# A change to a kernel

A Trainium2 kernel in raw Bass. Each change is traced through the code before it is run; then its result is given, and at the end why.

## The kernel

This version passes the check below. Parts that the changes do not touch are left out, as marked.

~~~python
from contextlib import ExitStack
import concourse.bass as bass
from concourse import mybir
F32 = mybir.dt.float32
F32R = mybir.dt.float32r
I32 = mybir.dt.int32
ALU = mybir.AluOpType
ACT = mybir.ActivationFunctionType
P = 128
EPS = 1e-5
LOW = -40.0
HIGH = 40.0
T = 256
NT = T // P
# ... lines 15 to 21 stand in the diff
    NS = a_log.shape[0]
    HID = w1.shape[1]
    KD, ET, KH = DIM // P, DI // P, HID // P
    CHUNKS = BATCH * SEQ // T
    PER_SEQ = SEQ // T
    CB = BATCH * SEQ // TB
    HALO = TAPS - 1
# ... lines 29 to 31 left out
    ROW_B, ROW_C, ROW_DT = 0, 32, 64
    assert DIM == 2 * P and DI == 4 * P and NT == 2 and NS % 2 == 0 and CHUNKS % 2 == 0 and CHUNKS >= 4
    x_rows = x.rearrange("b (c n p) d -> p (b c) n d", p=P, n=NT)
    x1_rows = x1_dram.rearrange("b (c n p) d -> p (b c) n d", p=P, n=NT)
    x1_rows_b = x1_dram.rearrange("b (c n p) d -> p (b c) n d", p=P, n=NTB)
    out_rows = out.rearrange("b (c n p) d -> p (b c) n d", p=P, n=NTB)
    with ExitStack() as ctx:
        def sb(name, shape, dt=F32, where=ctx):
            return where.enter_context(nc.sbuf_tensor(name, shape, dt))
        def sem(name):
            return ctx.enter_context(nc.semaphore(name))
        ident = sb("ident", [P, P])
# ... lines 44 to 51 left out
        a_only = ctx.enter_context(ExitStack())
# ... lines 53 to 57 left out
        xn = sb("xn", [P, NT, DIM], where=a_only)
        xnT = sb("xnT", [P, KD, T], where=a_only)
        xp = sb("xp", [P, ET, HALO + T], where=a_only)
# ... lines 61 to 66 left out
        neg_a = sb("neg_a", [P, NS], where=a_only)
        keep = sb("keep", [P, CHUNKS + 1], where=a_only)
        keep_next = sb("keep_next", [P, 2], where=a_only)
        bn = sb("bn", [P, NT, 6], where=a_only)
        mv = sb("mv", [P, NT, 2], where=a_only)
        log_var = sb("log_var", [P, NT], where=a_only)
        rstd = sb("rstd", [P, NT], where=a_only)
        sig = sb("sig", [P, ET, T], where=a_only)
        xc = sb("xc", [P, ET, T], where=a_only)
        ssm = sb("ssm", [P, 2, T], where=a_only)
# ... lines 77 to 87 stand in the diff
        gT = gsig[:].rearrange("p n d -> p (n d)").rearrange("p (e t) -> p e t", t=T)
# ... lines 89 to 96 stand in the diff
        a_only.close()
        xb = sb("xb", [P, 2, NTB, DIM])
        bn_b = sb("bn_b", [P, NTB, 6])
# ... lines 100 to 106 left out
        with ExitStack() as whole_only:
            whole = {name: sb(f"{name}_whole", shape, where=whole_only) for name, shape in row_shapes.items()}
        high, low = {}, {}
        for name, shape in row_shapes.items():
            high[name] = sb(f"{name}_high", shape, F32R)
            low[name] = sb(f"{name}_low", shape, F32R)
        silu_b = sb("silu_b", [P, 2, TB])
# ... lines 114 to 124 stand in the diff
        a_ready = sem("a_ready")
        diag_ready = sem("diag_ready")
        x_in = sem("x_in")
# ... lines 128 to 132 left out
        front_full = sem("front_full")
        front_taken = sem("front_taken")
# ... lines 135 to 142 left out
        decay_ready = sem("decay_ready")
        ub_ready = sem("ub_ready")
        scan_done = sem("scan_done")
        carry_ready = sem("carry_ready")
# ... lines 147 to 154 stand in the diff
        g_turned = sem("g_turned")
        gT_ready = sem("gT_ready")
        y_out_full = sem("y_out_full")
        xres_in = sem("xres_in")
        x1_ready = sem("x1_ready")
        x1_out = sem("x1_out")
        def after(eng, s, value):
            if not (isinstance(value, int) and value <= 0):
# ... lines 163 to 180 stand in the diff
            after(eng, front_taken, front_job(c, k) + 1)
        def bodies(norm, front, scan, post, start, eng):
            def body(c, par, has_norm, has_front, has_post):
                def between(n):
                    if has_post:
                        post(c - 1, 1 - par, n)
                    if has_front:
                        front(c + 1, 1 - par, n)
                    if has_norm:
                        norm(c + 2, par, n)
                scan(c, par, between, has_front)
            for n in range(NS):
                norm(0, 0, n)
            for n in range(NS):
                front(0, 0, n)
            start()
            for n in range(NS):
# ... lines 198 to 206 stand in the diff
            for n in steps:
                post(CHUNKS - 1, 1, n)
        def sigmoid(dst, src, ready, value, step, base, act):
            after(act, ready, value)
            nc.scalar.activation(dst, src, ACT.Exp, scale=-1.0).then_inc(step, 1)
# ... lines 212 to 214 left out
            nc.scalar.activation(dst, dst, ACT.Exp, scale=-1.0).then_inc(step, 1)
# ... lines 216 to 254 left out
        def split_turn(c, d):
            return d if isinstance(c, int) and c == 0 else split_job(c - 1, S_T + d)
        def wide_slot(par, k):
            return (KD + SJOBS * par + k) % WIDE
        def wide_turn_slot(par, d):
            return wide_slot(1 - par, S_T + d)
        def pass_a_over(eng):
            eng.wait_ge(x1_out, 16 * CHUNKS)
            eng.wait_ge(carry_ready, NS * CHUNKS)
        def on_flag(eng, pass_b):
            eng.wait_ge(flag_ready, 1)
            value = eng.value_load(flag[0:1, 0:1])
            with eng.If(value == 0):
                pass_b(True)
            with eng.Else():
                pass_b(False)
        def ring_job(c, k):
            if isinstance(c, int) and c == CB - 1 and k >= J_H2:
# ... lines 273 to 286 left out
        def _(sp):
            def both(first, first_value, second, second_value):
                values = [v if isinstance(v, int) else sp.snap(v) for v in (first_value, second_value)]
                if not (isinstance(first_value, int) and isinstance(second_value, int)):
                    sp.wait_ge(setup, 7)
                after(sp, first, values[0])
                after(sp, second, values[1])
            def load_x(c, par):
                both(xn_ready, c - 1, x_in, 16 * c)
                sp.dma_start(x_sb[:, par:par + 1], x_rows[:, bass.ds(c, 1)]).then_inc(x_in, 16)
            load_x(0, 0)
            sp.dma_start(w_in_sb[:], w_in.rearrange("(k p) n -> p k n", p=P)).then_inc(weights_in, 16)
            sp.dma_start(conv_w_sb[:], conv_w.rearrange("(e p) o k -> p e (o k)", p=P)).then_inc(weights_in, 16)
            for dst, src in ((conv_b_sb, conv_b), (w_dt_sb, w_dt), (b_dt_sb, b_dt), (d_sb, d_skip)):
                sp.dma_start(dst[:], src).then_inc(weights_in, 16)
            sp.dma_start(neg_a[:], a_log.rearrange("(o n) -> o n", o=1).to_broadcast([P, NS])).then_inc(weights_in, 16)
            sp.dma_start(w_out_sb[:], w_out.rearrange("(k p) n -> p k n", p=P)).then_inc(weights_in, 16)
            sp.wait_ge(setup, 7)
            w_x_rows = w_x.rearrange("(k p) n -> p k n", p=P)
            sp.dma_start(w_x_sb[:, :, ROW_B:ROW_B + NS], w_x_rows[:, :, 0:NS]).then_inc(weights_in, 16)
# ... lines 307 to 345 stand in the diff
                    load_b(c + 1, 1 - par)
                both(out_ready, c + 1, out_stored, 16 * c)
                sp.dma_start(out_rows[:, bass.ds(c, 1)], out_sb[:, par:par + 1]).then_inc(out_stored, 16)
            def pass_b(exact):
                bodies_b(sp, body)
                sp.wait_ge(out_stored, 16 * CB)
            on_flag(sp, pass_b)
        @block.gpsimd
        def _(pool):
            nc.gpsimd.memset(w_x_sb[:], 0.0).then_inc(setup, 1)
            nc.gpsimd.memset(ident[:], 1.0).then_inc(setup, 1)
            nc.gpsimd.memset(eps[:], EPS).then_inc(setup, 1)
# ... lines 358 to 364 stand in the diff
            nc.gpsimd.memset(keep[:, 0:CHUNKS:PER_SEQ], 0.0).then_inc(setup, 1)
            pool.wait_ge(setup, 9)
# ... lines 367 to 391 stand in the diff
                    nc.gpsimd.tensor_tensor(g[:], g[:], gsig[:], ALU.mult).then_inc(g_ready, 1)
            bodies(lambda c, par, n: None, front, scan, post, lambda: None, pool)
            last_post(post)
# ... lines 395 to 401 left out
        def _(act):
            nc.scalar.preload_act_table_set("natural_log_exp_and_others")
            act.wait_ge(setup, 9)
            def after_setup(s, value):
                value = value if isinstance(value, int) else act.snap(value)
                act.wait_ge(setup, 9)
                after(act, s, value)
            def take_front(c, k, dst, src):
                act.wait_ge(front_full, front_job(c, k) + 1)
                nc.scalar.activation(dst, src, ACT.Copy).then_inc(front_taken, 1)
# ... lines 412 to 421 stand in the diff
                    nc.scalar.activation(log_var[:], mv[:, :, 1], ACT.Ln, bias=eps[:, 0:1]).then_inc(logvar_done, 1)
                    act.wait_ge(logvar_done, c + 1)
                    nc.scalar.activation(rstd[:], log_var[:], ACT.Exp, scale=-0.5).then_inc(rstd_ready, 1)
# ... lines 425 to 433 stand in the diff
                    after(act, keep_ready, c)
                    nc.scalar.activation(xp[:, :, 0:HALO], xp[:, :, T:T + HALO], ACT.Copy,
                                         scale=goes_on).then_inc(halo_ready, 1)
                    act.wait_ge(halo_ready, c + 1)
                if n in ACT_AT["xp"]:
                    j = ACT_AT["xp"].index(n)
                    take_front(c, F_XP + j, xp[:, 2 * j:2 * j + 2, HALO:], front_bank(F_XP + j).rearrange("p (e t) -> p e t", e=2))
                if n in ACT_AT["conv"]:
                    j = ACT_AT["conv"].index(n)
                    act.wait_ge(front_full, front_job(c, F_CONV + j) + 1)
# ... lines 444 to 446 left out
                    last.then_inc(front_taken, 1)
# ... lines 448 to 451 left out
                if n == ACT_AT["z"]:
                    after(act, g_turned, 2 * (c - 1))
                    act.wait_ge(front_full, front_job(c, F_DT) + 1)
                    for e in range(ET):
                        last = nc.scalar.activation(z[:, e], front_bank(F_DT)[:, 0:T], ACT.Identity, scale=w_dt_sb[:, e:e + 1], bias=b_dt_sb[:, e:e + 1])
                    last.then_inc(front_taken, 1)
                if n == ACT_AT["soft"]:
                    act.wait_ge(zmin_ready, c + 1)
                    nc.scalar.activation(soft[:], soft[:], ACT.Exp).then_inc(soft_step, 1)
                    act.wait_ge(soft_step, 2 * c + 1)
                    nc.scalar.activation(soft[:], soft[:], ACT.Ln, bias=1.0).then_inc(soft_step, 1)
                if n == ACT_AT["c"]:
# ... lines 464 to 471 stand in the diff
                if n in ACT_AT["gT"]:
                    j = ACT_AT["gT"].index(n)
                    act.wait_ge(g_turned, 2 * c + j + 1)
                    nc.scalar.activation(gT[:, 2 * j:2 * j + 2], post_bank.rearrange("p (e t) -> p e t", e=2), ACT.Copy).then_inc(gT_ready, 1)
            def rstd_of(c):
# ... lines 477 to 479 left out
                nc.scalar.activation(rstd_b[:], log_var_b[:], ACT.Exp, scale=-0.5).then_inc(rstd_b_ready, 1)
            def scan(c, par, between, more):
                if isinstance(c, int) and c == 0:
                    act.wait_ge(diag_ready, 1)
                act.wait_ge(dt_ready, c + 1)
# ... lines 485 to 496 stand in the diff
            bodies(norm, front, scan, post, lambda: None, act)
            last_post(post)
            act.wait_ge(mlp_weights_in, 16 * 10)
            def take(job, dst, func, scale, done):
                bank, place, of_bank = job
                act.wait_ge(ring_full, place + 1)
                nc.scalar.activation(dst, ring[bank], func, scale=scale).then_inc(ring_taken[bank], 1)
# ... lines 504 to 514 left out
            def high_gated(c, par, o):
                row = split_job(c, o)
                act.wait_ge(wide_ready, row + 1)
                nc.scalar.activation(high["act1"][:, o], wide[:, wide_slot(par, o)], ACT.Copy).then_inc(high_ready, 1)
            def pass_b(exact):
                def body(c, par, more):
                    for o in range(KH):
                        if not exact:
                            after(act, gated_ready, KH * c + o - 1)
                        elif o >= 2:
                            act.wait_ge(wide_ready, split_job(c, o - 2) + 1)
                        take(ring_job(c, J_L1 + 2 * o), silu_b[:, o % 2], ACT.Silu, scales[:, 0, o:o + 1], silu_b_ready)
                        if exact and o >= 1:
                            high_gated(c, par, o - 1)
                    if exact:
                        high_gated(c, par, KH - 1)
                    for o in range(KH):
                        if more and o == 2:
                            rstd_of(c + 1)
                        if exact:
                            take_wide(ring_job(c, J_H1 + o), split_job(c, S_H1 + o), wide_slot(par, S_H1 + o), ACT.Gelu, scales[:, 2, o:o + 1])
                        else:
                            take(ring_job(c, J_H1 + o), whole["act2"][:, o], ACT.Gelu, scales[:, 2, o:o + 1], hidden1_ready)
                    if more:
                        turned_rows(c + 1, 1 - par, exact)
                    for o in range(KH):
                        if exact:
                            slot = wide_slot(par, S_H2 + o - (0 if more else KD))
                            take_wide(ring_job(c, J_H2 + o), split_job(c, S_H2 + o), slot, ACT.Gelu, scales[:, 3, o:o + 1])
                        else:
                            take(ring_job(c, J_H2 + o), whole["act1"][:, o], ACT.Gelu, scales[:, 3, o:o + 1], hidden2_ready)
                if exact:
                    nc.scalar.activation(rounded["w1"][:], full["w1"][:], ACT.Copy).then_inc(rounded_act, 1)
# ... lines 548 to 552 left out
        def _(dve):
            dve.wait_ge(setup, 9)
# ... lines 555 to 563 left out
            def norm(c, par, n):
                if n == DVE_AT["stats"]:
# ... lines 566 to 569 left out
                    dve.wait_ge(setup, 9)
# ... lines 571 to 582 left out
            def front(c, par, n):
                if n == DVE_AT["low"]:
                    wait_taken(dve, c, F_CONV + 1)
                    nc.vector.tensor_scalar(xc[:], xc[:], LOW, None, ALU.max).then_inc(low_ready, 1)
                if n == DVE_AT["silu"]:
                    dve.wait_ge(silu_step, 3 * c + 3)
                    nc.vector.tensor_tensor(xc[:], xc[:], sig[:], ALU.mult).then_inc(xc_ready, 1)
                if n == DVE_AT["z"]:
                    wait_taken(dve, c, F_DT)
                    nc.vector.tensor_scalar(soft[:], z[:], HIGH, None, ALU.min).then_inc(zmin_ready, 1)
                if n == DVE_AT["dt"]:
                    dve.wait_ge(soft_step, 2 * c + 2)
                    nc.vector.tensor_tensor(dt[:, par], z[:], soft[:], ALU.max).then_inc(dt_ready, 1)
            def post(c, par, n):
                if n == DVE_AT["gate_low"]:
                    for q in range(NT):
                        dve.wait_ge(y_added[q], NS * (c + 1))
                    nc.vector.tensor_scalar(g[:], acc[:, par], LOW, None, ALU.max).then_inc(gm_ready, 1)
# ... lines 601 to 609 stand in the diff
                    last = nc.vector.bn_stats(bn_b[:, q], xb[:, par, q])
                last.then_inc(bn_b_done, 1)
                dve.wait_ge(setup, 9)
# ... lines 613 to 616 left out
            def normalize_b(c, par):
                dve.wait_ge(rstd_b_ready, c + 1)
                for q in range(NTB):
                    last = nc.vector.tensor_scalar(xn_b[:, q], xb[:, par, q], mv_b[:, q, 0:1], rstd_b[:, q:q + 1],
                                                   ALU.subtract, ALU.mult)
                last.then_inc(xn_b_ready, 1)
# ... lines 623 to 633 stand in the diff
                        if n == 0:
# ... lines 635 to 641 stand in the diff
                    if n + 1 < NS:
                        recur(n + 1)
                    add_y(n)
                    between(n)
                    if last_body(c) and n == B_FIRST["stats"]:
# ... lines 647 to 649 left out
                    if isinstance(c, int) and c == 1 and n == 1:
                        dve.wait_ge(count_ready, 1)
                        nc.vector.tensor_copy(flag[:], post_bank[0:1, 0:1]).then_inc(flag_ready, 1)
# ... lines 653 to 658 left out
            def look_at_weights(step):
                if step == 0:
                    dve.wait_ge(mlp_weights_in, 16 * 10)
                    nc.vector.tensor_tensor(low_bits, pieces[0], pieces[1], ALU.bitwise_or).then_inc(flag_step, 1)
                    nc.vector.memset(ones[:], 1.0).then_inc(flag_step, 1)
# ... lines 664 to 670 left out
                elif step == last_or + 1:
                    nc.vector.tensor_scalar(low_bits, low_bits, LOW_MASK, None, ALU.bitwise_and).then_inc(flag_step, 1)
                elif step == last_or + 2:
# ... lines 674 to 679 stand in the diff
                bank, place, of_bank = ring_job(c, J_L1 + 2 * o + 1)
                dve.wait_ge(silu_b_ready, KH * c + o + 1)
                dve.wait_ge(ring_full, place + 1)
                if exact:
                    row = split_job(c, o)
                    after(dve, rows_split, row - WIDE + 1)
# ... lines 686 to 688 left out
                nc.vector.scalar_tensor_tensor(out=dst, in0=ring[bank], scalar=scales[:, 1, o:o + 1], in1=silu_b[:, o % 2],
                                               op0=ALU.mult, op1=ALU.mult).then_inc(ring_taken[bank], 1)
# ... lines 691 to 706 left out
            def pass_b(exact):
                def body(c, par, more):
                    for o in range(KH):
                        gate(c, par, o, exact)
                        if exact and o >= 1:
                            low_gated(c, par, o - 1)
                    if exact:
                        low_gated(c, par, KH - 1)
                    if more:
                        stats_b(c + 1, 1 - par)
                    for o in range(KH):
                        if more and o == 3:
                            normalize_b(c + 1, 1 - par)
                        if exact:
                            split("act2", o, split_job(c, S_H1 + o), wide_slot(par, S_H1 + o))
                    if exact:
                        if more:
                            split_turned(c + 1, 1 - par)
                        for o in range(KH):
                            split("act1", o, split_job(c, S_H2 + o), wide_slot(par, S_H2 + o - (0 if more else KD)))
                    for j in range(NTB // 2):
                        bank, place, of_bank = ring_job(c, J_OUT + j)
                        dve.wait_ge(ring_full, place + 1)
                        nc.vector.tensor_tensor(prod_b[:, 2 * j:2 * j + 2], ring[bank].rearrange("p (n d) -> p n d", n=2),
                                                s3_row[:].rearrange("p (o d) -> p o d", o=1).to_broadcast([P, 2, DIM]),
                                                ALU.mult).then_inc(ring_taken[bank], 1)
                        dve.wait_ge(ring_taken[bank], of_bank + 1)
                    after(dve, out_stored, 16 * (c - 1))
                    nc.vector.tensor_tensor(out_sb[:, par], prod_b[:], xb[:, par], ALU.add).then_inc(out_ready, 1)
# ... lines 736 to 743 left out
                bodies_b(dve, body)
            on_flag(dve, pass_b)
        @block.tensor
        def _(pe):
            pe.wait_ge(setup, 9)
            def select(row):
# ... lines 750 to 756 stand in the diff
                            last = nc.tensor.transpose(front_bank(F_XN)[:, d * T + q * P:d * T + (q + 1) * P], xn[:, q, d * P:(d + 1) * P], ident[:])
                    last.then_inc(front_full, 1)
                    if isinstance(c, int) and c == 0:
                        pe.wait_ge(weights_in, 16 * 11)
                if n == PE_AT["next_xp"] and not first_norm(c):
# ... lines 762 to 768 stand in the diff
                        last = nc.tensor.matmul(front_bank(F_XP + j)[:, i * T:(i + 1) * T], w_in_sb[:, d, e * P:(e + 1) * P], xnT[:, d],
                                                start=(d == 0), stop=(d == KD - 1))
                last.then_inc(front_full, 1)
            def convolve(c, j, i):
# ... lines 773 to 780 stand in the diff
                                            start=(tap == 0), stop=(tap == TAPS - 1))
                if i == 1:
                    last.then_inc(front_full, 1)
            def front(c, par, n):
                if n == PE_AT["xp"]:
                    if first_norm(c):
                        wait_taken(pe, c, F_XN)
                        project(c, 0)
                    project(c, 1)
                for j in range(2):
                    for i in range(2):
                        if n == PE_AT["conv"][j][i]:
                            convolve(c, j, i)
                if n == PE_AT["ssm"]:
                    front_work(c, par, F_SSM)
                if n == PE_AT["dt"]:
                    front_work(c, par, F_DT)
                if n == PE_AT["c"]:
                    front_work(c, par, F_C)
                if n in PE_AT["acc"]:
# ... lines 801 to 813 stand in the diff
                        last = nc.tensor.transpose(bank[:, q * P:(q + 1) * P], ssm[:, par, q * P:(q + 1) * P], ident[:])
                else:
                    q = job - F_ACC
                    for d in range(KD):
                        nc.tensor.matmul(bank, xnT[:, d, q * P:(q + 1) * P], w_in_sb[:, d, DI:2 * DI], start=(d == 0), stop=False)
                    for e in range(ET):
                        last = nc.tensor.matmul(bank[:, e * P:(e + 1) * P], xc[:, e, q * P:(q + 1) * P], d_diag[:, e],
                                                start=False, stop=(e == ET - 1))
                last.then_inc(front_full, 1)
            def post(c, par, n):
# ... lines 824 to 835 left out
                if n in PE_AT["out"]:
                    q = PE_AT["out"].index(n)
                    if q == 0:
                        pe.wait_ge(gT_ready, 2 * (c + 1))
                    for e in range(ET):
                        last = nc.tensor.matmul(post_bank[:, q * DIM:(q + 1) * DIM], gT[:, e, q * P:(q + 1) * P], w_out_sb[:, e],
# ... lines 842 to 852 stand in the diff
                return ring[bank]
            def turn_rows(c):
                pe.wait_ge(xn_b_ready, c + 1)
                for d in range(KD):
                    bank = free(turn_job(c, d))
                    for q in range(NTB):
# ... lines 859 to 880 stand in the diff
                        turn_rows(0)
# ... lines 882 to 891 stand in the diff
                def weights_of(name):
                    return rounded[name] if exact else full[name]
                def parts_of(name):
                    return (high[name], low[name]) if exact else (whole[name],)
# ... lines 896 to 915 left out
                def body(c, par, more):
# ... lines 917 to 956 left out
                pe.wait_ge(x1_ready, CHUNKS)
# ... lines 958 to 961 left out
def kernel(**inputs):
# ... lines 963 to 966 left out
    def turn(w):
# ... lines 968 to 970 left out
    arrays = {
        "x": a["attn_x"], "w_in": turn(a["attn_W_in"]), "conv_w": a["attn_conv_w"], "conv_b": columns(a["attn_conv_b"]),
        "w_x": turn(a["attn_W_x"]), "w_dt": columns(a["attn_W_dt"]), "b_dt": columns(a["attn_b_dt"]),
        "a_log": a["attn_A_log"], "d_skip": columns(a["attn_D"]), "w_out": turn(a["attn_W_out"]),
        "w1": turn(a["ffn_w1_w"]), "s1": columns(a["ffn_w1_s"]), "w2": turn(a["ffn_w2_w"]), "s2": columns(a["ffn_w2_s"]),
        "h1": turn(a["ffn_h1_w"]), "t1": columns(a["ffn_h1_s"]), "h2": turn(a["ffn_h2_w"]), "t2": columns(a["ffn_h2_s"]),
        "w3": turn(a["ffn_w3_w"]), "s3": a["ffn_w3_s"],
# ... lines 978 to 985 stand in the diff
~~~

## The check

Each version is built for the chip and then run in the instruction-level simulator with its race detector on. The run must end, and the outputs must be finite and agree with the reference within bounds. A version can fail by a data race, a semaphore race, a deadlock, NaN or inf, wrong values, a read of memory that it has not written, or a refusal by the build. The simulator fills memory that was never written with NaN and refuses most reads of bytes that still belong to an earlier tile. The race detector takes semaphore waits and drains, with what follows from them, as order. Queue order serves between TensorE's matmuls and transposes, except in the row-tile case below; on another engine it does not order a compute instruction's write after an earlier compute instruction's read, whatever the distance. It also counts as data races, when nothing orders them, two engines on one PSUM bank and 32-partition quadrant, reads included; two matmuls from different row tiles of one tiling mode into one bank and quadrant; and two Pool instructions in which different Q7 cores both read or both write the same 16 partitions, the cores being counted from each operand's start partition. A wait on an engine's compute instruction covers its earlier compute instructions. Most reads of SBUF or PSUM bytes last written under another tensor's name are refused, padding included.

## Change 1, to the kernel above

~~~diff
--- before.py
+++ after.py
@@ -15,7 +15,7 @@
 TB = 512
 NTB = TB // P
 def program(nc, x, w_in, conv_w, conv_b, w_x, w_dt, b_dt, a_log, d_skip, w_out,
-            w1, s1, w2, s2, h1, t1, h2, t2, w3, s3, x1_dram, out):
+            w1, s1, w2, s2, h1, t1, h2, t2, w3, s3, b_dram, x1_dram, out):
     BATCH, SEQ, DIM = x.shape
     DI = w_out.shape[0]
     TAPS = conv_w.shape[-1]
@@ -77,11 +77,13 @@
         c_tok = sb("c_tok", [P, 2, NT, NS], where=a_only)
         dt = sb("dt", [P, 2, ET, T], where=a_only)
         u = sb("u", [P, 2, ET, T], where=a_only)
-        b_row = sb("b_row", [P, 2, 2, T], where=a_only)
-        ub = sb("ub", [P, 2, ET, 1 + T], where=a_only)
-        decay = sb("decay", [P, 2, ET, 1 + T], where=a_only)
-        h = sb("h", [P, 2, ET, 1 + T], where=a_only)
+        b_row = sb("b_row", [P, NS, T], where=a_only)
+        ub = sb("ub", [P, 2, ET, T], where=a_only)
+        h = sb("h", [P, 2, ET, T], where=a_only)
         carry = sb("carry", [P, NS, ET], where=a_only)
+        a_dt = sb("a_dt", [P, 2, NS, ET], where=a_only)
+        enter = sb("enter", [P, NS, ET], where=a_only)
+        b_u = sb("b_u", [P, NS, ET], where=a_only)
         acc = sb("acc", [P, 2, NT, DI], where=a_only)
         gsig = sb("gsig", [P, NT, DI], where=a_only)
         g = sb("g", [P, NT, DI], where=a_only)
@@ -89,8 +91,8 @@
         z = g[:].rearrange("p n d -> p (n d)").rearrange("p (e t) -> p e t", t=T)
         soft = sig
         low_bits = gsig[:].rearrange("p n d -> p (n d)").bitcast(I32)
-        x_res = sb("x_res", [P, 2, NT, DIM], where=a_only)
-        x1_sb = sb("x1_sb", [P, 2, NT, DIM], where=a_only)
+        x_res = sb("x_res", [P, NT, DIM], where=a_only)
+        x1_sb = sb("x1_sb", [P, NT, DIM], where=a_only)
         low_found = sb("low_found", [P, 1], I32, where=a_only)
         not_exact = sb("not_exact", [P, 1], where=a_only)
         ones = sb("ones", [P, 1], where=a_only)
@@ -114,11 +116,11 @@
         prod_b = sb("prod_b", [P, NTB, DIM])
         out_sb = sb("out_sb", [P, 2, NTB, DIM])
         banks = ctx.enter_context(nc.psum_tensor("banks", [P, 8, 512], F32))
-        turned = [[banks[:, NT * s + n, :] for n in range(NT)] for s in range(2)]
-        front_banks = [banks[:, 4 + n, :] for n in range(2)]
-        post_bank = banks[:, 6, :]
-        pair_bank = banks[:, 7, :]
-        ring = [banks[:, (4 + n) % 8, :] for n in range(6)]
+        decay = [banks[:, 2 * s:2 * s + 2, :].rearrange("p b f -> p (b f)") for s in range(2)]
+        turned = [banks[:, 4 + n, :] for n in range(NT)]
+        the_front_bank = banks[:, 6, :]
+        post_bank = banks[:, 7, :]
+        ring = [banks[:, n, :] for n in (6, 0, 1, 2, 3, 4)]
         weights_in = sem("weights_in")
         mlp_weights_in = sem("mlp_weights_in")
         setup = sem("setup")
@@ -147,8 +149,13 @@
         keep_ready = sem("keep_ready")
         turn_full = [sem(f"turn_full{n}") for n in range(NT)]
         y_added = [sem(f"y_added{n}") for n in range(NT)]
-        pair_full = sem("pair_full")
-        pair_taken = sem("pair_taken")
+        b_written = sem("b_written")
+        b_in = [sem(f"b_in{half}") for half in range(2)]
+        decay_clear = sem("decay_clear")
+        a_dt_mul = sem("a_dt_mul")
+        a_dt_ready = sem("a_dt_ready")
+        b_u_ready = sem("b_u_ready")
+        enter_ready = sem("enter_ready")
         gm_ready = sem("gm_ready")
         gate_step = sem("gate_step")
         g_ready = sem("g_ready")
@@ -163,18 +170,20 @@
                 eng.wait_ge(s, value)
         FJ = 10
         F_XN, F_XP, F_CONV, F_SSM, F_DT, F_C, F_ACC = 0, 1, 3, 5, 6, 7, 8
-        DVE_AT = dict(stats=3, normalize=11, low=5, silu=7, z=10, dt=12, gate_low=0, x1=14)
-        ACT_AT = dict(rstd=12, xn=0, xp=(2, 3), conv=(6, 7), silu=8, ssm=10, soft=13, c=12, acc=(14, 15), gate=5, gT=(8, 10), z=12)
-        PE_AT = dict(xn=13, next_xp=15, xp=0, conv=((1, 2), (3, 4)), ssm=8, dt=9, c=9, acc=(11, 12), gT=(6, 7), out=(10, 14))
-        POOL_AT = dict(u=15, gate=6)
-        B_FIRST = dict(stats=3, rstd=8, normalize=7, turn=10)
-        PAIRS = NS // 2
+        DVE_AT = dict(stats=3, normalize=11, low=5, silu=7, z=9, dt=11, gate_low=0, x1=14)
+        ACT_AT = dict(rstd=12, xn=15, xp=(1, 2), conv=(4, 6), silu=8, ssm=10, soft=12, c=12, acc=(13, 14), gate=5, gT=(8, 10), z=11)
+        PE_AT = dict(xn=13, next_xp=15, xp=0, conv=((1, 2), (3, 4)), ssm=8, dt=9, c=10, acc=(11, 12), gT=(6, 7), out=(10, 14))
+        POOL_AT = dict(u=14, gate=6)
+        B_FIRST = dict(stats=3, rstd=8, normalize=7, turn=NS - 1)
+        HALF = NS // 2
+        def decay_rows(n):
+            return decay[n % 2].rearrange("p (e t) -> p e t", t=T)
         def first_norm(c):
             return isinstance(c, int) and c < 2
         def last_body(c):
             return isinstance(c, int) and c == CHUNKS - 1
         def front_bank(k):
-            return front_banks[k % 2]
+            return the_front_bank
         def front_job(c, k):
             return FJ * c + k
         def wait_taken(eng, c, k):
@@ -198,9 +207,8 @@
                 norm(1, 1, n)
             body(0, 0, True, True, False)
             body(1, 1, True, True, True)
-            with eng.Fori(1, CHUNKS // 2 - 1) as pair:
-                body(2 * pair, 0, True, True, True)
-                body(2 * pair + 1, 1, True, True, True)
+            for c in range(2, CHUNKS - 2):
+                body(c, c % 2, True, True, True)
             body(CHUNKS - 2, 0, False, True, True)
             body(CHUNKS - 1, 1, False, False, True)
         def last_post(post, steps=range(NS)):
@@ -307,39 +315,47 @@
             sp.dma_start(w_x_sb[:, :, ROW_C:ROW_C + NS], w_x_rows[:, :, NS:2 * NS]).then_inc(weights_in, 16)
             with nc.allow_non_contiguous_dma(reason="the one column of dt, once"):
                 sp.dma_start(w_x_sb[:, :, ROW_DT:ROW_DT + 1], w_x_rows[:, :, 2 * NS:]).then_inc(weights_in, 16)
-            def load_res(c, par):
-                both(x1_ready, c - 1, xres_in, 16 * c)
-                sp.dma_start(x_res[:, par:par + 1], x_rows[:, bass.ds(c, 1)]).then_inc(xres_in, 16)
-            def store_x1(c, par):
-                both(x1_ready, c + 1, x1_out, 16 * c)
-                sp.dma_start(x1_rows[:, bass.ds(c, 1)], x1_sb[:, par:par + 1]).then_inc(x1_out, 16)
+            def load_res(c):
+                after(sp, x1_ready, c)
+                sp.dma_start(x_res[:], x_rows[:, c]).then_inc(xres_in, 16)
+            def store_x1(c):
+                sp.wait_ge(x1_ready, c + 1)
+                sp.dma_start(x1_rows[:, c], x1_sb[:]).then_inc(x1_out, 16)
+            def write_b(c, par):
+                sp.wait_ge(front_taken, front_job(c, F_SSM) + 1)
+                sp.dma_start(b_dram[c], ssm[ROW_B:ROW_B + NS, par]).then_inc(b_written, 16)
+            def read_b(c, half):
+                sp.wait_ge(b_written, 16 * (c + 1))
+                after(sp, ub_ready, 2 * (NS * (c - 1) + HALF * (half + 1)))
+                rows = slice(HALF * half, HALF * (half + 1))
+                sp.dma_start(b_row[:, rows], b_dram[c:c + 1, rows].to_broadcast([P, HALF, T])).then_inc(b_in[half], 16)
             load_x(1, 1)
-            load_res(0, 0)
-            load_res(1, 1)
+            load_res(0)
+            write_b(0, 0)
+            read_b(0, 0)
             for dst, src in ((full["w1"], w1), (full["w2"], w2), (full["h1"], h1), (full["h2"], h2), (full["w3"], w3)):
                 sp.dma_start(dst[:], src.rearrange("(k p) n -> p k n", p=P)).then_inc(mlp_weights_in, 16)
             for k, s in enumerate((s1, s2, t1, t2)):
                 sp.dma_start(scales[:, k], s).then_inc(mlp_weights_in, 16)
             sp.dma_start(s3_row[:], s3.rearrange("(o n) -> o n", o=1).to_broadcast([P, DIM])).then_inc(mlp_weights_in, 16)
-            load_x(2, 0)
-            load_x(3, 1)
-            with sp.Fori(1, CHUNKS // 2 - 1) as pair:
-                for k in range(2):
-                    c = 2 * pair + k
-                    load_x(c + 2, k)
-                    store_x1(c - 2, k)
-                    load_res(c, k)
-            for c in (CHUNKS - 2, CHUNKS - 1):
-                store_x1(c - 2, c % 2)
-                load_res(c, c % 2)
             def load_b(c, par):
                 both(out_ready, c - 1, xb_in, 16 * c)
                 sp.dma_start(xb[:, par:par + 1], x1_rows_b[:, bass.ds(c, 1)]).then_inc(xb_in, 16)
-            sp.wait_ge(front_full, FJ * CHUNKS)
-            sp.wait_ge(x1_out, 16 * (TB // T))
-            load_b(0, 0)
-            for c in (CHUNKS - 2, CHUNKS - 1):
-                store_x1(c, c % 2)
+            for c in range(CHUNKS):
+                read_b(c, 1)
+                if c + 2 < CHUNKS:
+                    load_x(c + 2, c % 2)
+                if c + 1 < CHUNKS:
+                    write_b(c + 1, 1 - c % 2)
+                    read_b(c + 1, 0)
+                else:
+                    sp.wait_ge(front_full, FJ * CHUNKS)
+                    sp.wait_ge(x1_out, 16 * (TB // T))
+                    load_b(0, 0)
+                if c >= 1:
+                    store_x1(c - 1)
+                    load_res(c)
+            store_x1(CHUNKS - 1)
             pass_a_over(sp)
             def body(c, par, more):
                 if more:
@@ -358,7 +374,7 @@
             nc.gpsimd.memset(keep[:], 1.0).then_inc(setup, 1)
             nc.gpsimd.memset(carry[:], 0.0).then_inc(setup, 1)
             nc.gpsimd.memset(xp[:], 0.0).then_inc(setup, 1)
-            nc.gpsimd.memset(decay[:, :, :, 0:1], 0.0).then_inc(setup, 1)
+            nc.gpsimd.memset(ones[:], 1.0).then_inc(setup, 1)
             pool.wait_ge(setup, 7)
             nc.gpsimd.affine_select(out=ident[:], in_=ident[:], compare_op=ALU.is_equal, fill=0.0, base=0,
                                     pattern=[[-1, P]], channel_multiplier=1).then_inc(setup, 1)
@@ -367,25 +383,41 @@
             def front(c, par, n):
                 if n == POOL_AT["u"]:
                     pool.wait_ge(dt_ready, c + 1)
+                    nc.gpsimd.tensor_tensor(a_dt[:, par], dt[:, par, :, 0].rearrange("p (o e) -> p o e", o=1).to_broadcast([P, NS, ET]),
+                                            neg_a[:].rearrange("p (n o) -> p n o", o=1).to_broadcast([P, NS, ET]),
+                                            ALU.mult).then_inc(a_dt_mul, 1)
                     nc.gpsimd.tensor_tensor(u[:, par], dt[:, par], xc[:], ALU.mult).then_inc(u_ready, 1)
+            def carry_out(c, par, n):
+                pool.wait_ge(scan_done, NS * c + n + 1)
+                pool.wait_ge(keep_ready, c + 1)
+                after(pool, enter_ready, 2 * c + n // HALF + 1)
+                nc.gpsimd.tensor_tensor(carry[:, n, :], h[:, n % 2, :, T - 1],
+                                        keep_next[:, par:par + 1].to_broadcast([P, ET]), ALU.mult).then_inc(carry_ready, 1)
+            def enter_half(c, par, half):
+                rows = slice(HALF * half, HALF * (half + 1))
+                pool.wait_ge(b_in[half], 16 * (c + 1))
+                after(pool, ub_ready, 2 * (NS * (c - 1) + HALF * (half + 1)))
+                nc.gpsimd.tensor_tensor(b_u[:, rows], u[:, par, :, 0].rearrange("p (o e) -> p o e", o=1).to_broadcast([P, HALF, ET]),
+                                        b_row[:, rows, 0:1].to_broadcast([P, HALF, ET]), ALU.mult).then_inc(b_u_ready, 1)
+                pool.wait_ge(a_dt_ready, c + 1)
+                after(pool, carry_ready, NS * (c - 1) + HALF * (half + 1))
+                nc.gpsimd.tensor_tensor(enter[:, rows], a_dt[:, par, rows], carry[:, rows], ALU.mult).then_inc(enter_ready, 1)
+                pool.wait_ge(b_u_ready, 2 * c + half + 1)
+                pool.wait_ge(enter_ready, 2 * c + half + 1)
             def scan(c, par, between, more):
                 pool.wait_ge(u_ready, c + 1)
-                pool.wait_ge(keep_ready, c + 1)
-                def carry_out(n):
-                    pool.wait_ge(scan_done, NS * c + n + 1)
-                    nc.gpsimd.tensor_tensor(carry[:, n, :], h[:, n % 2, :, T],
-                                            keep_next[:, par:par + 1].to_broadcast([P, ET]), ALU.mult).then_inc(carry_ready, 1)
                 for n in range(NS):
-                    if n % 2 == 0:
-                        pool.wait_ge(pair_taken, PAIRS * c + n // 2 + 1)
+                    if n % HALF == 0:
+                        enter_half(c, par, n // HALF)
                     after(pool, scan_done, NS * c + n - 1)
-                    nc.gpsimd.tensor_tensor(ub[:, n % 2, :, 1:], u[:, par],
-                                            b_row[:, (n // 2) % 2, n % 2:n % 2 + 1, :].to_broadcast([P, ET, T]),
+                    nc.gpsimd.tensor_tensor(ub[:, n % 2, :, 0], b_u[:, n], enter[:, n], ALU.add).then_inc(ub_ready, 1)
+                    nc.gpsimd.tensor_tensor(ub[:, n % 2, :, 1:], u[:, par, :, 1:], b_row[:, n:n + 1, 1:].to_broadcast([P, ET, T - 1]),
                                             ALU.mult).then_inc(ub_ready, 1)
                     if n >= 1:
-                        carry_out(n - 1)
+                        carry_out(c, par, n - 1)
+                    elif c >= 1:
+                        carry_out(c - 1, 1 - par, NS - 1)
                     between(n)
-                carry_out(NS - 1)
             def post(c, par, n):
                 if n == POOL_AT["gate"]:
                     pool.wait_ge(gate_step, 3 * c + 3)
@@ -412,10 +444,6 @@
             def take_acc(c, par, q):
                 after(act, gm_ready, c - 1)
                 take_front(c, F_ACC + q, acc[:, par, q], front_bank(F_ACC + q))
-            def take_pair(c, k):
-                act.wait_ge(pair_full, PAIRS * c + k + 1)
-                after(act, ub_ready, NS * c + 2 * k - 2)
-                nc.scalar.activation(b_row[:, k % 2], pair_bank.rearrange("p (n t) -> p n t", n=2), ACT.Copy).then_inc(pair_taken, 1)
             def norm(c, par, n):
                 if n == ACT_AT["rstd"]:
                     act.wait_ge(stats_ready, c + 1)
@@ -425,9 +453,9 @@
                     if isinstance(c, int) and c == 0:
                         act.wait_ge(weights_in, 16 * 11)
                         nc.scalar.activation(neg_a[:], neg_a[:], ACT.Exp).then_inc(a_ready, 1)
-            def front(c, par, n):
                 if n == ACT_AT["xn"]:
                     take_front(c, F_XN, xnT[:].rearrange("p k t -> p (k t)"), front_bank(F_XN))
+            def front(c, par, n):
                 if n == ACT_AT["xp"][0]:
                     act.wait_ge(front_full, front_job(c, F_XP) + 1)
                     goes_on = keep[:, 0:1] if isinstance(c, int) and c == 0 else keep_next[:, 1 - par:2 - par]
@@ -464,8 +492,9 @@
                     take_front(c, F_C, c_tok[:, par], front_bank(F_C)[:, 0:NT * P].rearrange("p (n r) -> p n r", n=NT)[:, :, ROW_C:ROW_C + NS])
                 if n in ACT_AT["acc"]:
                     take_acc(c, par, ACT_AT["acc"].index(n))
-                if n == 15:
-                    take_pair(c, 0)
+                if n == NS - 1:
+                    act.wait_ge(a_dt_mul, c + 1)
+                    nc.scalar.activation(a_dt[:, par], a_dt[:, par], ACT.Exp).then_inc(a_dt_ready, 1)
             def post(c, par, n):
                 if n == ACT_AT["gate"]:
                     sigmoid(gsig[:], g[:], gm_ready, c + 1, gate_step, 3 * c, act)
@@ -485,12 +514,8 @@
                 after_setup(carry_ready, NS * (c - 1))
                 nc.scalar.activation(keep_next[:, par:par + 1], keep[:, bass.ds(c + 1, 1)], ACT.Copy).then_inc(keep_ready, 1)
                 for n in range(NS):
-                    if n % 2 == 1:
-                        take_pair(c, (n + 1) // 2) if n < NS - 1 else None
                     after(act, scan_done, NS * c + n - 1)
-                    after(act, carry_ready, NS * (c - 1) + n + 1)
-                    nc.scalar.activation(ub[:, n % 2, :, 0], carry[:, n, :], ACT.Copy)
-                    nc.scalar.activation(decay[:, n % 2, :, 1:], dt[:, par], ACT.Exp, scale=neg_a[:, n:n + 1]).then_inc(decay_ready, 1)
+                    nc.scalar.activation(decay_rows(n)[:, :, 1:], dt[:, par, :, 1:], ACT.Exp, scale=neg_a[:, n:n + 1]).then_inc(decay_ready, 1)
                     between(n)
                     if last_body(c) and n == B_FIRST["rstd"]:
                         rstd_of(0)
@@ -601,9 +626,9 @@
                 if n == DVE_AT["x1"]:
                     dve.wait_ge(y_out_full, c + 1)
                     dve.wait_ge(xres_in, 16 * (c + 1))
-                    after(dve, x1_out, 16 * (c - 1))
-                    nc.vector.tensor_tensor(x1_sb[:, par].rearrange("p n d -> p (n d)"), post_bank,
-                                            x_res[:, par].rearrange("p n d -> p (n d)"), ALU.add).then_inc(x1_ready, 1)
+                    after(dve, x1_out, 16 * c)
+                    nc.vector.tensor_tensor(x1_sb[:].rearrange("p n d -> p (n d)"), post_bank,
+                                            x_res[:].rearrange("p n d -> p (n d)"), ALU.add).then_inc(x1_ready, 1)
             def stats_b(c, par):
                 dve.wait_ge(xb_in, 16 * (c + 1))
                 for q in range(NTB):
@@ -623,11 +648,11 @@
             def scan(c, par, between, more):
                 def recur(n):
                     dve.wait_ge(decay_ready, NS * c + n + 1)
-                    dve.wait_ge(ub_ready, NS * c + n + 1)
+                    dve.wait_ge(ub_ready, 2 * (NS * c + n + 1))
                     for q in range(NT):
                         after(dve, turn_full[q], NS * c + n - 1)
                     after(dve, carry_ready, NS * c + n - 1)
-                    nc.vector.tensor_tensor_scan(h[:, n % 2].rearrange("p e t -> p (e t)"), decay[:, n % 2].rearrange("p e t -> p (e t)"),
+                    nc.vector.tensor_tensor_scan(h[:, n % 2].rearrange("p e t -> p (e t)"), decay[n % 2],
                                                  ub[:, n % 2].rearrange("p e t -> p (e t)"), 0.0, ALU.mult, ALU.add).then_inc(scan_done, 1)
                 def add_y(n):
                     for q in range(NT):
@@ -635,7 +660,7 @@
                             wait_taken(dve, c, F_ACC + q)
                         dve.wait_ge(turn_full[q], NS * c + n + 1)
                         after(dve, y_added[q], NS * c + n)
-                        nc.vector.scalar_tensor_tensor(out=acc[:, par, q], in0=turned[n % 2][q], scalar=c_tok[:, par, q, n:n + 1], in1=acc[:, par, q],
+                        nc.vector.scalar_tensor_tensor(out=acc[:, par, q], in0=turned[q], scalar=c_tok[:, par, q, n:n + 1], in1=acc[:, par, q],
                                                        op0=ALU.mult, op1=ALU.add).then_inc(y_added[q], 1)
                 recur(0)
                 for n in range(NS):
@@ -674,6 +699,9 @@
                     nc.vector.tensor_reduce(low_found[:], low_bits, mybir.AxisListType.X, ALU.max).then_inc(flag_step, 1)
                 else:
                     nc.vector.tensor_scalar(not_exact[:], low_found[:], 0.0, None, ALU.not_equal).then_inc(flag_step, 1)
+            for s in range(2):
+                nc.vector.memset(decay_rows(s)[:, :, 0:1], 0.0).then_inc(decay_clear, 1)
+            dve.wait_ge(decay_clear, 2)
             bodies(norm, front, scan, post, lambda: None, dve)
             dve.wait_ge(mlp_weights_in, 16 * 10)
             def gate(c, par, o, exact):
@@ -750,7 +778,7 @@
                 return ident[:, row:row + 1].to_broadcast([P, P])
             def norm(c, par, n):
                 if n == PE_AT["xn"]:
-                    wait_taken(pe, c, F_XN - 2)
+                    wait_taken(pe, c, F_XN - 1)
                     pe.wait_ge(xn_ready, c + 1)
                     for q in range(NT):
                         for d in range(KD):
@@ -762,7 +790,7 @@
                     wait_taken(pe, c, F_XN)
                     project(c, 0)
             def project(c, j):
-                wait_taken(pe, c, F_XP + j - 2)
+                wait_taken(pe, c, F_XP + j - 1)
                 for i in range(2):
                     e = 2 * j + i
                     for d in range(KD):
@@ -773,8 +801,7 @@
                 if isinstance(c, int) and c == 0 and i == j == 0:
                     pe.wait_ge(diag_ready, 1)
                 if i == 0:
-                    wait_taken(pe, c, F_CONV + j - 2)
-                    wait_taken(pe, c, F_XP + j)
+                    wait_taken(pe, c, F_CONV + j - 1)
                 e = 2 * j + i
                 for tap in range(TAPS):
                     last = nc.tensor.matmul(front_bank(F_CONV + j)[:, i * T:(i + 1) * T], conv_diag[:, e, tap], xp[:, e, tap:tap + T],
@@ -801,13 +828,12 @@
                     front_work(c, par, F_ACC + PE_AT["acc"].index(n))
             def front_work(c, par, job):
                 bank = front_bank(job)
-                wait_taken(pe, c, job - 2)
+                wait_taken(pe, c, job - 1)
                 if job == F_SSM:
                     pe.wait_ge(xc_ready, c + 1)
                     for e in range(ET):
                         last = nc.tensor.matmul(bank[:, 0:T], w_x_sb[:, e], xc[:, e], start=(e == 0), stop=(e == ET - 1))
                 elif job == F_DT:
-                    wait_taken(pe, c, F_SSM)
                     last = nc.tensor.matmul(bank[:, 0:T], select(ROW_DT), ssm[:, par], start=True, stop=True)
                 elif job == F_C:
                     for q in range(NT):
@@ -842,11 +868,6 @@
                                                 start=(e == 0), stop=(e == ET - 1))
                     if q == NT - 1:
                         last.then_inc(y_out_full, 1)
-            def pair_rows(c, par, k):
-                after(pe, pair_taken, PAIRS * c + k)
-                for j in range(2):
-                    last = nc.tensor.matmul(pair_bank[:, j * T:(j + 1) * T], select(ROW_B + 2 * k + j), ssm[:, par], start=True, stop=True)
-                last.then_inc(pair_full, 1)
             def free(job):
                 bank, place, of_bank = job
                 after(pe, ring_taken[bank], of_bank)
@@ -859,22 +880,14 @@
                         last = nc.tensor.transpose(bank[:, q * P:(q + 1) * P], xn_b[:, q, d * P:(d + 1) * P], ident[:])
                     last.then_inc(ring_full, 1)
             def scan(c, par, between, more):
-                if isinstance(c, int) and c == 0:
-                    pair_rows(0, 0, 2)
                 for n in range(NS):
                     pe.wait_ge(scan_done, NS * c + n + 1)
                     for q in range(NT):
-                        after(pe, y_added[q], NS * c + n - 1)
+                        after(pe, y_added[q], NS * c + n)
                         for e in range(ET):
-                            last = nc.tensor.transpose(turned[n % 2][q][:, e * P:(e + 1) * P], h[:, n % 2, e, 1 + q * P:1 + (q + 1) * P], ident[:])
+                            last = nc.tensor.transpose(turned[q][:, e * P:(e + 1) * P], h[:, n % 2, e, q * P:(q + 1) * P], ident[:])
                         last.then_inc(turn_full[q], 1)
                     between(n)
-                    if n % 2 == 1:
-                        k = (n + 5) // 2
-                        if k < PAIRS:
-                            pair_rows(c, par, k)
-                        elif more:
-                            pair_rows(c + 1, 1 - par, k - PAIRS)
                     if last_body(c) and n == B_FIRST["turn"]:
                         wait_taken(pe, c, F_ACC)
                         wait_taken(pe, c, F_ACC + 1)
@@ -882,10 +895,7 @@
                 if isinstance(c, int) and c == 0:
                     pe.wait_ge(flag_step, FLAG_STEPS)
                     nc.tensor.matmul(post_bank[0:1, 0:1], not_exact[:], ones[:], start=True, stop=True).then_inc(count_ready, 1)
-            def start():
-                pair_rows(0, 0, 0)
-                pair_rows(0, 0, 1)
-            bodies(norm, front, scan, post, start, pe)
+            bodies(norm, front, scan, post, lambda: None, pe)
             last_post(post)
             pe.wait_ge(mlp_weights_in, 16 * 10)
             def pass_b(exact):
@@ -978,8 +988,9 @@
     }
     nc = bacc.Bacc("TRN2", target_bir_lowering=False, num_devices=1)
     args = [nc.dram_tensor(f"in_{k}", arrays[k].shape, mybir.dt.from_np(arrays[k].dtype), kind="ExternalInput").ap() for k in _INS]
+    b_rows = nc.dram_tensor("b_scratch", (arrays["x"].shape[0] * arrays["x"].shape[1] // T, 16, T), F32, kind="Internal").ap()
     x1 = nc.dram_tensor("x1_scratch", arrays["x"].shape, F32, kind="Internal").ap()
     out = nc.dram_tensor("out", arrays["x"].shape, F32, kind="ExternalOutput").ap()
-    program(nc, *args, x1, out)
+    program(nc, *args, b_rows, x1, out)
     r = run_bass_kernel_spmd(nc, [{f"in_{k}": arrays[k] for k in _INS}], core_ids=[0])
     return r.results[0]["out"]
~~~

### Trace

1. The diff, hunk by hunk.
- Signature, `b_dram`, `b_scratch`: a new DRAM tensor [CHUNKS, 16, T].
- SBUF: `b_row` becomes [P, NS, T]; `ub` and `h` lose a column; `decay` leaves SBUF; `a_dt`, `enter`, `b_u` are added; `x_res` and `x1_sb` become single.
- PSUM: `decay` in banks 0-3, `turned` in 4-5, front bank 6, post bank 7, `ring` on (6,0,1,2,3,4).
- Semaphores: the pair ones go; `b_written`, `b_in`, `decay_clear`, `a_dt_*`, `b_u_ready`, `enter_ready` arrive.
- Schedule tables move; `Fori` becomes a Python loop.
- SP: residual loads, x1 stores and the B row trip through DRAM are reordered.
- Pool: `ones` memset, `a_dt`, `carry_out`, `enter_half`, and two `ub` writes per n.
- ACT: pair copies and the `ub` seed go; `a_dt` Exp is added; `xn` moves into norm.
- DVE: x1 waits, `ub_ready` doubled, `decay` memsets.
- PE: waits one job back, single `turned`, pair matmuls removed.

2. Space. `b_row` +12288 bytes, `ub` -32, `h` -32, `decay` -8224, new small buffers +1024, `x_res` and `x1_sb` -4096: net +928 bytes per partition. HID is not printed, so no total can be formed.

3. `decay` in PSUM. Each slot is 4*256 fp32, two banks. ACT writes n after `scan_done` NS*c+n-1, so scan n-2 is finished and DVE reads the other pair of banks. Column 0 is zeroed by DVE before its bodies; ACT's first write follows `dt_ready`, a later DVE instruction. The scan takes one PSUM input and `ub` from SBUF, within the Trainium skill's PSUM page limit of one PSUM tensor input for VectorE. Legal and ordered.

4. `turned` single. PE overwrites bank 4+q after `y_added[q]` >= NS*c+n, meaning adds 0..n-1 are done; DVE reads after `turn_full[q]` n+1. `h` slot reuse waits for transposes and carries through n-2. No bank clash.

5. Does the single front bank lock the engines? PE conv at n=3 waits for F_CONV taken by ACT at 4, which needs scans 0..2; these need only earlier work of the engines. DVE z at 9 waits for ACT z at 11, needing scans 0..9, while recur(10) is already issued. DVE dt at 11 waits for ACT soft at 12, needing scans 0..10. PE xn at 13 waits for ACT acc at 14, needing scans 0..12, already issued. ACT at 15 needs `a_dt_mul` from Pool 14, which needs scans through 13. Each lead is covered; no cycle in a middle chunk. The prologue has norm(0), front(0), norm(1) in job order, so F_XN of chunk 1 waits for F_ACC+1 of chunk 0, already taken in front(0).

6. B rows. `write_b(c)` follows the taking of F_SSM; `read_b` waits for `b_written` 16*(c+1) and, for reuse, `ub_ready` 2*(NS*(c-1)+HALF*(half+1)). For c=1, half 0 that is 16, the uses of rows 0-7 in chunk 0. Pool waits for `b_in[half]` 16*(c+1); the next DMA on that semaphore starts only after Pool has consumed the former, so increments do not mix. An overwrite of `ssm[:, par]` two chunks later follows scans that depend on that trip. Ordered.

7. The entry term. `a_dt` is multiplied by Pool after `dt_ready`, exponentiated by ACT, and read after `a_dt_ready`. The negation of `neg_a` is on lines left out. `b_u` and `enter` are each waited on before `ub` column 0 reads them. Values: column 0 is b*u + exp(a*dt)*carry with decay 0, which restarts each e correctly. `carry[:, n]` is overwritten only after `enter_ready` 2c+n//HALF+1.

8. x1. DVE at chunk c waits for `x1_out` 16*c and `xres_in` 16*(c+1); SP stores c-1 after `x1_ready` c, then loads residual c. For c=1: store 0 and load 1 in iteration 1, used in body 2. `load_b(0, 0)` needs `x1_out` 32, stores 0 and 1 issued in iterations 1 and 2. It closes.

9. Turn to pass B. `turn_rows(0)` now runs at n=15, after all scans, so banks 6 and 0 are idle if its two jobs take ring places 0 and 1 (`turn_job` is left out). Bank 4 comes later in the ring, and the later PE work sits behind `pe.wait_ge(x1_ready, CHUNKS)` by its printed place.

10. Carry counting. Is `carry_ready` still brought to every value waited for? Formerly each scan ran `carry_out(n - 1)` for n=1..15 and then `carry_out(NS - 1)`: 16 per chunk. Now n=1..15 gives carries 0..14, and at n=0 `elif c >= 1: carry_out(c - 1, 1 - par, NS - 1)` gives the former chunk's last. Chunk 0 makes 15; each later chunk makes 1+15. With CHUNKS=4 and NS=16: 15, 31, 47, 63. Nothing follows the loop in the last scan.

11. Who needs the 64th? `enter_half(c, ..., 1)` needs NS*c, at most 48 for c=3. ACT's `after_setup(carry_ready, NS * (c - 1))` needs at most 32. recur(15) in chunk 3 needs NS*3+14=62, raised at Pool n=14. But the unchanged `pass_a_over` says `eng.wait_ge(carry_ready, NS * CHUNKS)`, 64, and SP calls `pass_a_over(sp)` after `store_x1(CHUNKS - 1)`.

12. Might the left-out Pool lines after `last_post(post)` raise it? The diff does not touch them, and before the change `carry_out` was local to `scan`, with the in-scan calls alone reaching NS*CHUNKS. A call there by that name would have failed in the passing version. Every printed increment stops at NS*CHUNKS-1.

13. Weighing: SBUF reuse, PSUM banks and DMA counts close. The missing last carry is certain on every schedule: SP stays at `pass_a_over`, never loads the later pass-B rows nor stores output, and engines waiting on them stay too. The forecast is a hang between the two passes.

Verdict before the run: it deadlocks (chance of passing: 4 in 100).

### Result

The version deadlocked.

~~~text
DeadlockException: Deadlock detected!
simulate(): machine quiescent with 40 timeline(s) still parked — deadlock:
  core 0 I-17128: parked on SemWait { wait: SyncWait { sync_type: semaphore, id: 124, ant_name: Some("carry_ready"), wait_mode: sem_ge_imm, wait_value: Some(512), wait_reg: None }, receive_overhead_ns: 11 }
  core 0 I-27049: parked on SemWait { wait: SyncWait { sync_type: semaphore, id: 156, ant_name: Some("ring_taken2"), wait_mode: sem_ge_imm, wait_value: Some(1), wait_reg: None }, receive_overhead_ns: 29 }
~~~

## Trying a fix

Steps 10 to 13 found this fault: one wait for `carry_ready` stands at 512, which is `NS * CHUNKS` in `pass_a_over`, while the Pool calls raise 511. The message prints two of 40 timelines; the wait on `ring_taken2` likely follows from the same stall.

~~~diff
--- before.py
+++ after.py
@@ -419,4 +419,6 @@
                         carry_out(c - 1, 1 - par, NS - 1)
                     between(n)
+                if last_body(c):
+                    carry_out(c, par, NS - 1)
             def post(c, par, n):
                 if n == POOL_AT["gate"]:
~~~

Pool makes the last carry after its last loop, so the count reaches 512 and still covers all of Pool's scan accesses before pass B reuses their SBUF. The call waits for the last scan, for a `keep_ready` and an `enter_ready` that are already due, and the final post follows it, so no cycle forms. No space is added. The risk left is a fault in pass B or a race that the hang hid, in the new `ring` banks above all. Chance of passing: 85 in 100.

The patched version passed the check.

The pass confirms that the last `carry_ready` increment was missing and that no second fault hid behind it in the simulator (the patched version was not run on a chip). It cures the fault and gives up no overlap: Pool's final gate already needs the last scan's `y_added`. The extra carry is never used as data, so lowering the wait in `pass_a_over` to `NS * CHUNKS - 1` was another way to mend it. That the `ring_taken2` park follows from the stall rests on left-out lines.

## Why change 1 failed

A wait above the sum of all increments on its semaphore never ends, whatever the schedule. That comes from the code; the Trainium skill's page on debugging hangs lists unsatisfiable semaphore waits as a cause. Before the change each chunk's `scan` closed with its own `carry_out(NS - 1)`, so no chunk depended on a successor to complete its count. A chip would hang too (not run).

The trace in hindsight. The forecast was right. Steps 10 and 11 decided it, and their four-chunk example scales to the count of the run. Step 12 rested on left-out Pool lines, argued from the old local `carry_out`; the message agrees that nothing there raised the last count. Step 9 also rested on the left-out `turn_job`, and step 7 left the sign of `neg_a` open. The deadlock by itself does not settle those; the patched version keeps these lines, and its pass supports them in the simulator.

To carry over. When a change moves a loop's last increment into the next iteration, sum the increments including the final iteration, and compare the total with every wait on that semaphore, those outside the edited lines included.
